# A change to a kernel

A Trainium2 kernel in Tile. Each change is traced through the code before it is run; then its result is given, and at the end why.

## The inputs

The reference program's inputs, by name, type and shape:

~~~text
x: float32 [2, 128, 64, 64]
L0_conv_ln1_w: float32 [128]
L0_conv_w_qkv: float32 [640, 128]
L0_conv_w_dw: float32 [640, 1, 3, 3]
L0_conv_temperature: float32 [4, 1, 1]
L0_conv_w_po: float32 [128, 128]
L0_conv_ln2_w: float32 [128]
L0_conv_w_proj: float32 [128, 128]
L0_conv_b_proj: float32 [128]
L1_conv_w2: float32 [128, 128, 1, 3]
L1_conv_p6w: float32 [1, 128, 7, 1]
L1_conv_w7: float32 [128, 1, 1, 5]
L1_conv_w8: float32 [128, 1, 5, 5]
L1_conv_p9w: float32 [1, 1, 7, 128]
L2_conv_kr_w: float32 [32, 32, 64, 33]
L2_conv_kr_x: float32 [32, 32, 64, 33]
L2_conv_kr_y: float32 [32, 32, 64, 33]
L2_conv_kr_z: float32 [32, 32, 64, 33]
L2_conv_ki_w: float32 [32, 32, 64, 33]
L2_conv_ki_x: float32 [32, 32, 64, 33]
L2_conv_ki_y: float32 [32, 32, 64, 33]
L2_conv_ki_z: float32 [32, 32, 64, 33]
L3_conv_wq: float32 [128, 128]
L3_conv_bq: float32 [128]
L3_conv_wk: float32 [128, 128]
L3_conv_bk: float32 [128]
L3_conv_wv: float32 [128, 128]
L3_conv_bv: float32 [128]
~~~

## The kernel

This version passes the check below. Parts that the changes do not touch are left out, as marked.

~~~python
import math
from contextlib import ExitStack, contextmanager
import numpy as np
import concourse.bass as bass
import concourse.tile as tile
from concourse import mybir
from concourse._compat import with_exitstack
F32 = mybir.dt.float32
AF = mybir.ActivationFunctionType
ALU = mybir.AluOpType
AX = mybir.AxisListType
PSUM = bass.MemoryType.PSUM
B, C, H, W = 2, 128, 64, 64
S = H * W
CH = 512
NCH = S // CH
ROWS = CH // W
NQT = S // 128
FW = W // 2 + 1
# ... lines 20 to 54 left out
    second = dict(k)
# ... lines 56 to 66 left out
def _packed(blocks):
    where, at, parts = {}, 0, []
# ... lines 69 to 86 left out
    for n, _ in enumerate(main):
        if n % every == every - 1:
            next(side, None)
    for _ in side:
        pass
def _group_stats(nc, pool, psum_tile, x, cst, eps_t):
    st = pool.tile([128, NCH, 6], F32, tag="gn_st", name="gn_st")
# ... lines 94 to 99 left out
    mean = pool.tile([128, 1], F32, tag="gn_mean", name="gn_mean")
# ... lines 101 to 109 left out
    rstd = pool.tile([128, 1], F32, tag="gn_rstd", name="gn_rstd")
# ... lines 111 to 129 left out
                ps = ps_pool.tile([128, 2, CH], F32, tag="sp", name="ps_max")
# ... lines 131 to 143 left out
        pt = ps_pool.tile([128, 2, CH], F32, tag="sp", name="ps_maxt")
# ... lines 145 to 150 left out
def _attn_pass(nc, p_pool, ps_pool, acc_pool, blocks, q, k, values, hs, d, nh, done):
    waiting = []
    acc = [None]
    def multiply(qb, kt, p, w):
        if kt == 0 and p == 0:
            acc[0] = acc_pool.tile([128, CH], F32, tag="acc", name="ps_acc")
        for jj in range(2):
            r = hs * (p + jj)
            nc.tensor.matmul(
                acc[0][r : r + hs, :],
                values(kt, p + jj),
                w[:, jj, :],
                start=(kt == 0),
                stop=(kt == NQT - 1),
            )
        if kt == NQT - 1 and p + 2 == nh:
            done(qb, acc[0])
    for qb in range(NCH):
        qm = blocks[qb % len(blocks)]
        _own_rows(nc, qm, q, slice(qb * CH, (qb + 1) * CH), hs, d + 1, nh)
        for kt in range(NQT):
            for p in range(0, nh, 2):
                ps = ps_pool.tile([128, 2, CH], F32, tag="sp", name="ps_s")
# ... lines 174 to 181 left out
                w = p_pool.tile([128, 2, CH], F32, tag="weights", name="weights")
                nc.scalar.activation(w, ps, AF.Exp)
                waiting.append((qb, kt, p, w))
                if len(waiting) > 1:
                    multiply(*waiting.pop(0))
                yield
    for x in waiting:
# ... lines 189 to 191 left out
def _layer0_general(ctx, tc, X, a, cst, eps5):
    nc = tc.nc
    HS, D, NH = 64, 32, 2
    one = ctx.enter_context(tc.tile_pool(name="l0_one", bufs=1))
    small = ctx.enter_context(tc.tile_pool(name="l0_small", bufs=2))
    spp = ctx.enter_context(tc.tile_pool(name="l0_sp", bufs=3, space=PSUM))
    accp = ctx.enter_context(tc.tile_pool(name="l0_acc", bufs=2, space=PSUM))
    def sp():
        return spp.tile([128, 2, CH], F32, tag="sp", name="ps_sp")
    def acc():
        return accp.tile([128, CH], F32, tag="acc", name="ps_acc")
# ... lines 203 to 216 left out
    with tc.tile_pool(name="l0_w", bufs=2) as wp:
# ... lines 218 to 225 left out
    vt = one.tile([128, NQT, 2, 3, 32], F32, name="vt")
# ... lines 227 to 239 left out
        nc.tensor.matmul(pv, cst["mean"], sq, start=True, stop=True)
# ... lines 241 to 246 left out
        ps = acc()
# ... lines 248 to 257 left out
    def top(t):
# ... lines 259 to 266 left out
    for b in range(B):
        x = X[:, b, :]
        with tc.tile_pool(name="l0_xn", bufs=1) as xp, tc.tile_pool(name="l0_ch", bufs=5) as cp:
            mean, rstd = _group_stats(nc, small, acc, x, cst, eps5)
# ... lines 271 to 384 left out
        with tc.tile_pool(name="l0_p", bufs=3) as pp, tc.tile_pool(name="l0_fin", bufs=5) as cp:
            q_blocks = _zero_blocks(nc, cp, 2, NH, CH, "q_block")
            def attend(t):
                def values(kt, j):
                    return vt[:, kt, t, j : j + 2, :].rearrange("p a d -> p (a d)")
                def done(qb, ac):
                    cols = slice(qb * CH, (qb + 1) * CH)
                    rec = cp.tile([128, CH], F32, tag="ch", name="rec")
                    for j in range(NH):
                        r = HS * j + 32 * (1 - j)
                        nc.scalar.copy(rec[32 * j : 32 * j + 32, :], ac[r : r + 32, :])
                    nc.vector.reciprocal(rec[0:64, :], rec[0:64, :])
                    o1 = cp.tile([128, CH], F32, tag="ch", name="o1")
                    rows = slice(64 * t, 64 * t + 64)
                    for j in range(NH):
                        h = 32 * (2 * t + j)
                        r = HS * j + 32 * j
                        nc.vector.tensor_mul(
                            o1[h : h + 32, :], ac[r : r + 32, :], rec[32 * j : 32 * j + 32, :]
                        )
                    nc.vector.tensor_add(o[rows, cols], o[rows, cols], o1[rows, :])
                return _attn_pass(
                    nc, pp, spp, accp, q_blocks, qs[t], ks[t], values, HS, D, NH, done
                )
# ... lines 409 to 423 left out
def _skewed(first, second, n, depth=1):
    waiting = []
    for i in range(n + depth):
        if i < n:
            waiting.append((i, first(i)))
        if i >= depth:
            second(*waiting.pop(0))
# ... lines 431 to 441 left out
def _layer1(ctx, tc, X, a, cst, here=None, there=None, consts=None):
    nc = tc.nc
    ctx.enter_context(_in_order(tc))
    one = ctx.enter_context(tc.tile_pool(name="l1_one", bufs=1))
    two = ctx.enter_context(tc.tile_pool(name="l1_two", bufs=2))
# ... lines 447 to 454 left out
    mhalf = one.tile([128, 1], F32, name="mhalf")
# ... lines 456 to 458 left out
    def prepared():
        nc.vector.tensor_scalar_mul(p6, p6, -1.0 / (math.sqrt(S) * math.sqrt(7 * C)))
        nc.vector.tensor_scalar_mul(d7, ident, w7[:, 2:3])
        fold = one.tile([128, 32], F32, name="fold")
        nc.vector.tensor_reduce(fold, ident.rearrange("p (j i) -> p i j", j=4), AX.X, ALU.add)
        for t, (w, s) in enumerate(ON_TILES):
            nc.vector.tensor_scalar_mul(dg[:, t, :], fold, (w7, w8)[w][:, s : s + 1])
    GP, TW = W + 8, W + 4
    def convolved(b, g, t2):
        x = X[:, b, :]
        xi = x.rearrange("p (h w) -> p h w", w=W)
        if here is not None:
            st = here[:, b]
        else:
            st = two.tile([128, 2], F32, tag="st", name="st")
# ... lines 474 to 505 left out
    def columns(g, xt):
# ... lines 507 to 523 left out
        for c in range(NCH):
            now, gw = gw, gathered(c + 1) if c + 1 < NCH else None
# ... lines 526 to 554 left out
    def on_tiles(g, t2, n):
        ps = [bank() for _ in range(4)]
        for t, (w, s) in enumerate(ON_TILES):
            for c in range(4):
                h0 = n * H // 2 + c * ROWS
                for r in range(4):
                    rows, to = slice(32 * r, 32 * r + 32), slice(32 * c, 32 * c + 32)
# ... lines 562 to 580 left out
    def weights(t3, swapped):
        t9 = two.tile([128, 7, C], F32, name="t9")
        for k in range(7):
            got = t3[:, 6 - k, :] if k > 2 else swapped[:, k * C : (k + 1) * C]
# ... lines 585 to 590 left out
        ps = bank()
# ... lines 592 to 600 left out
    def added(b, lo, x):
        to = X[:, b, lo : lo + x.free_size()]
        nc.vector.tensor_add(to, x, to)
    def some(gen, n):
        for _ in range(n):
# ... lines 606 to 618 left out
        for _ in range(NCH + 1):
# ... lines 620 to 626 left out
    ready = []
    for b in range(B):
        for c in range(NCH):
# ... lines 630 to 634 left out
            ready = [(b, c * CH, ps)]
# ... lines 636 to 639 left out
        if there is not None and b == 0:
            for x in ready:
                added(*x)
            ready = []
# ... lines 644 to 647 left out
PAIRS = (FW + 1) // 2
SIGN2 = ((1, -1, -1, -1), (1, 1, 1, -1), (1, -1, 1, 1), (1, 1, -1, 1))
def _weights_by_rows(nc, pool, a):
    tiles = {}
    for kb in range(BLOCKS2):
        for mirror in (False, True):
            lo = H - 4 - 4 * kb if mirror else 4 * kb + 1
            for part in "ri":
                name = f"w2_{part}{2 * kb + mirror}"
                t = pool.tile([128, 32, NF], F32, tag=name, name=name)
                for p in range(4):
                    array = a[f"L2_conv_k{part}_{'wxyz'[p]}"]
                    at, r0 = 0, lo
                    if lo == FH - 1:
                        nc.sync.dma_start(t[32 * p : 32 * p + 32, :, :FW], array[:, :, 0, :])
                        at, r0 = FW, lo + 1
# ... lines 664 to 670 left out
def _layer2(ctx, tc, X, weights, cst, src, here=None, there=None, beside=None):
    nc = tc.nc
    ctx.enter_context(_in_order(tc))
    one = ctx.enter_context(tc.tile_pool(name="l2_one", bufs=1))
    mhalf = one.tile([128, 1], F32, name="mhalf")
# ... lines 676 to 688 left out
    with tc.tile_pool(name="l2_a", bufs=3) as ap, tc.tile_pool(
        name="l2_aps", bufs=4, space=PSUM
    ) as aps:
# ... lines 692 to 701 left out
        st = here
        if st is None:
            st = ap.tile([128, 2], F32, tag="st", name="st")
            for _ in stats(0, st):
                pass
        for b in range(B):
# ... lines 708 to 711 left out
            if b + 1 < B:
                st = ap.tile([128, 2], F32, tag="st", name="st")
# ... lines 714 to 734 left out
                py = aps.tile([128, CH], F32, tag="py", name="ps_py")
# ... lines 736 to 749 left out
    two = ctx.enter_context(tc.tile_pool(name="l2_two", bufs=2))
    with tc.tile_pool(name="l2_e", bufs=4) as ep, tc.tile_pool(
        name="l2_ps", bufs=2, space=PSUM
    ) as psp, tc.tile_pool(name="l2_pz", bufs=1, space=PSUM) as pzp:
# ... lines 754 to 779 left out
        def placed(kb, m, got, image, e, scalar):
            row = (m - 1) % 4
            s, row = (1, 3 - row) if image else (0, row)
            def copied(r, p, n=1):
                to = slice(32 * p, 32 * p + 32 * n)
# ... lines 785 to 801 left out
        def together(*gens):
            gens = list(gens)
# ... lines 804 to 824 left out
        def products(ws, e, pz):
            z = two.tile([128, PAIRS, 2, 4, 16], F32, name="z", bufs=1)
            zf = z.rearrange("p j n a x -> p (j n a x)")
            for j in range(PAIRS):
                last = j == PAIRS - 1
# ... lines 830 to 877 left out
        def back(kb, direct, image):
            for b in range(B):
                pq = bank()
                m0 = 4 * kb + 1
                for j in range(4):
                    ends = m0 + j == FH - 1
                    to = pq[:, j * 128 : (j + 1) * 128]
# ... lines 885 to 895 left out
        def chain(*gens):
            for g in gens:
                yield from g
        def alongside(main, side, steps):
            done = 0
# ... lines 901 to 914 left out
        before, later = None, []
        for kb in range(BLOCKS2):
            direct, image = [], []
            e, es = es, [None, None]
            nxt = spectra(kb + 1) if kb + 1 < BLOCKS2 else []
            side, n = [], 0
            if nxt:
                side.append(rows_in(kb + 1, nxt[:2], (1, 0), es))
# ... lines 923 to 929 left out
            alongside(products(rows_of_weights(kb, False), e[0], pzs[0]), chain(*side), n)
            side, n = [turned(pzs[0], direct)], 4
            if nxt:
                side = later + [rows_in(kb + 1, nxt[2:], (1, 0), es)] + side
                n += 8 + 8 * len(later)
                later = []
            alongside(products(rows_of_weights(kb, True), e[1], pzs[1]), chain(*side), n)
            before = (direct, image)
        for _ in chain(turned(pzs[1], before[1]), back(BLOCKS2 - 1, *before)):
            pass
    if beside:
        beside()
    with tc.tile_pool(name="l2_c", bufs=3) as cp, tc.tile_pool(
        name="l2_cps", bufs=4, space=PSUM
    ) as cps:
        for b in range(B):
            xi = X[:, b, :].rearrange("p (h w) -> p h w", w=W)
            def turned_back(i):
# ... lines 948 to 955 left out
                for _ in range(2):
                    next(steps, None)
# ... lines 958 to 960 left out
            def added(i, zt):
                po = cps.tile([128, CH], F32, tag="po", name="ps_po")
                for n in range(4):
                    cols = slice(n * 128, (n + 1) * 128)
# ... lines 965 to 967 left out
            steps = iter(())
            if there is not None and b == 1:
                steps = _stats_steps(
# ... lines 971 to 975 left out
                    mhalf,
# ... lines 977 to 980 left out
def _layer3_general(ctx, tc, X, a, cst, src, out, eps5):
# ... lines 982 to 984 left out
    one = ctx.enter_context(tc.tile_pool(name="l3_one", bufs=1))
    qkp = ctx.enter_context(tc.tile_pool(name="l3_qk", bufs=2))
    two = ctx.enter_context(tc.tile_pool(name="l3_two", bufs=2))
    pp = ctx.enter_context(tc.tile_pool(name="l3_p", bufs=3))
    spp = ctx.enter_context(tc.tile_pool(name="l3_sp", bufs=3, space=PSUM))
# ... lines 990 to 992 left out
    def sp():
        return spp.tile([128, 2, CH], F32, tag="sp", name="ps_sp")
# ... lines 995 to 1005 left out
    nc.sync.dma_start(bv, a["L3_conv_bv"].to_broadcast([128, 192]))
    max_blocks = _zero_blocks(nc, one, 3, NH, 128, "max_block")
    q_blocks = _zero_blocks(nc, one, 2, NH, CH, "q_block")
    def normalized(b):
        x = X[:, b, :]
        mean, rstd = _group_stats(nc, two, lambda: sp()[:, 0, :], x, cst, eps5)
        g = one.tile([128, S], F32, tag="g", name="g")
        for c in range(NCH):
            cols = slice(c * CH, (c + 1) * CH)
            _normalized(nc, g[:, cols], x[:, cols], mean, rstd)
        return g
    def queries_keys(g, t):
        q = qkp.tile([128, S], F32, tag="q", name="q")
        k = qkp.tile([128, S], F32, tag="k", name="k")
        for c in range(NCH):
            cols = slice(c * CH, (c + 1) * CH)
            ps = sp()
# ... lines 1023 to 1029 left out
    def all_values(g):
        vt = one.tile([128, NQT, 4, 3, 16], F32, tag="vt", name="vt")
        for kt in range(0, NQT, 4):
            ps = sp()
            for i in range(4):
                got = ps[:, i // 2, (i % 2) * 192 : (i % 2 + 1) * 192]
                nc.tensor.matmul(
                    got, g[:, (kt + i) * 128 : (kt + i + 1) * 128], wv, start=True, stop=True
                )
            for i in range(4):
                got = ps[:, i // 2, (i % 2) * 192 : (i % 2 + 1) * 192]
                to = vt[:, kt + i].rearrange("p g a d -> p (g a d)")
                nc.vector.tensor_add(to, got, bv)
        return vt
    def attend(b, t, q, k, vt):
        rows = slice(64 * t, 64 * t + 64)
        def values(kt, j):
            i = j % 2
            return vt[:, kt, 2 * t + j // 2, i : i + 2, :].rearrange("p a d -> p (a d)")
        def done(qb, ac):
            cols = slice(qb * CH, (qb + 1) * CH)
            u = two.tile([128, CH], F32, tag="ch", name="u", bufs=4)
            nc.vector.tensor_copy(u, ac)
            ps = sp()
            nc.tensor.matmul(ps[rows, 0, :], k3["sel_out"], u, start=True, stop=True)
            nc.tensor.matmul(ps[rows, 1, :], k3["sel_sum"], u, start=True, stop=True)
            rec = two.tile([128, CH], F32, tag="ch", name="rec", bufs=4)
            nc.vector.reciprocal(rec[rows, :], ps[rows, 1, :])
            o = two.tile([128, CH], F32, tag="ch", name="o", bufs=4)
            nc.vector.tensor_mul(o[rows, :], ps[rows, 0, :], rec[rows, :])
            nc.vector.tensor_add(o[rows, :], o[rows, :], X[rows, b, cols])
            nc.sync.dma_start(out[b, rows, cols], o[rows, :])
        return _attn_pass(
            nc, pp, spp, accp, q_blocks, q, k, values, HS, D, NH, done
        )
    def top(q, k):
        return _max_pass(nc, two, spp, ident, max_blocks, q, k, HS, D, NH)
    g = normalized(0)
    qk = [queries_keys(g, 0)]
    for _ in top(*qk[0]):
        pass
    for b in range(B):
        vt = all_values(g)
        qk.append(queries_keys(g, 1))
        _weave(attend(b, 0, *qk[-2], vt), top(*qk[-1]), 1)
        if b + 1 < B:
            g = normalized(b + 1)
            qk.append(queries_keys(g, 0))
            _weave(attend(b, 1, *qk[-2], vt), top(*qk[-1]), 1)
        else:
            for _ in attend(b, 1, *qk[-1], vt):
                pass
LIMIT = 60.0
SUMMED = (8, 8, 8, 8)
F32R = mybir.dt.float32r
I32 = mybir.dt.int32
EXP_SCALE = 2.0**23 / math.log(2.0)
EXP_BIAS = -0.056912465706070565 * 2.0**23
EXP_TERMS = (
    -0.05306617170572281,
    1.286389708518982,
    0.8973912596702576,
    0.7359788417816162,
# ... lines 1093 to 1099 stand in the diff
    for (kt, p), at in BY_VECTOR.items():
        if p == pair:
            order.insert(at, kt)
    return order
ORDER = [_order(p) for p in range(2)]
ENGINES = (
    mybir.EngineType.PE,
    mybir.EngineType.DVE,
    mybir.EngineType.Activation,
# ... lines 1109 to 1111 left out
def _in_order(tc):
    block = tc.nc.cur_bb.bb.instructions
    start, last = len(block), {}
    yield
    for i in block[start:]:
        if i.engine in ENGINES:
            if i.engine in last:
                tc.add_manual_dep(
                    i,
                    last[i.engine],
# ... lines 1122 to 1126 left out
            last[i.engine] = i.name
# ... lines 1128 to 1139 left out
def _attn_four(nc, p_pool, ps_pool, q, k, multiply):
    waiting = []
    for qb in range(NCH):
        for kt in range(NQT):
            ps = [ps_pool.tile([128, 2, CH], F32, tag="sp", name="ps_s") for _ in range(2)]
            for j in range(4):
                rows = slice(32 * j, 32 * j + 32)
                for half in range(2):
                    to = slice(64 * half, 64 * half + 64)
                    nc.tensor.matmul(
                        ps[j // 2][to, j % 2, :],
                        k[rows, kt * 128 + 64 * half : kt * 128 + 64 * half + 64],
                        q[rows, qb * CH : (qb + 1) * CH],
# ... lines 1153 to 1155 left out
            w = p_pool.tile([128, 4, CH], F32, tag="weights", name="weights")
            for p in range(2):
                nc.scalar.activation(w[:, 2 * p : 2 * p + 2, :], ps[p], AF.Exp)
            waiting.append((qb, kt, w))
            if len(waiting) > 1:
                multiply(*waiting.pop(0))
            yield
    for x in waiting:
        multiply(*x)
# ... lines 1165 to 1171 left out
def _power(nc, pool, out, x, least, add, exponent):
    nc.vector.tensor_scalar(out, x, least, add, ALU.max, ALU.add)
    nc.gpsimd.tensor_tensor(out, out, exponent.to_broadcast(list(out.shape)), ALU.pow)
def _stats_steps(nc, pool, psum_tile, x, cst, mhalf, got):
    st = pool.tile([128, NCH, 6], F32, tag="gn_st", name="gn_st")
    for c in range(NCH):
        nc.vector.bn_stats(st[:, c, :], x[:, c * CH : (c + 1) * CH])
        yield
    mv = pool.tile([128, 2], F32, tag="gn_mv", name="gn_mv")
    nc.vector.bn_aggr(mv, st)
    yield
    pm = psum_tile()
    nc.tensor.matmul(pm[:, 0:1], cst["group"], mv[:, 0:1], start=True, stop=True)
    mean = got[:, 0:1]
    nc.vector.tensor_copy(mean, pm[:, 0:1])
    d = pool.tile([128, 1], F32, tag="gn_d", name="gn_d")
    nc.vector.tensor_sub(d, mv[:, 0:1], mean)
    e = pool.tile([128, 1], F32, tag="gn_e", name="gn_e")
    nc.vector.scalar_tensor_tensor(e, d, d, mv[:, 1:2], ALU.mult, ALU.add)
    yield
    pv = psum_tile()
    nc.tensor.matmul(pv[:, 0:1], cst["group"], e, start=True, stop=True)
    _power(nc, pool, got[:, 1:2], pv[:, 0:1], 0.0, 1e-5, mhalf)
    yield
def _group_stats_pow(nc, pool, psum_tile, x, cst, mhalf):
    got = pool.tile([128, 2], F32, tag="gn_got", name="gn_got")
    for _ in _stats_steps(nc, pool, psum_tile, x, cst, mhalf, got):
        pass
    return got[:, 0:1], got[:, 1:2]
@with_exitstack
def _layer0(ctx, tc, X, a, cst, worst, there, dram):
    nc = tc.nc
    one = ctx.enter_context(tc.tile_pool(name="f0_one", bufs=1))
    small = ctx.enter_context(tc.tile_pool(name="f0_small", bufs=2))
    cp = ctx.enter_context(tc.tile_pool(name="f0_ch", bufs=2))
    spp = ctx.enter_context(tc.tile_pool(name="f0_sp", bufs=3, space=PSUM))
    accp = ctx.enter_context(tc.tile_pool(name="f0_acc", bufs=1, space=PSUM))
    def sp():
        return spp.tile([128, 2, CH], F32, tag="sp", name="ps_sp")
    def acc(n):
        return accp.tile([128, CH], F32, tag=f"acc{n}", name=f"ps_acc{n}")
    ident = cst["ident"]
    mhalf = one.tile([128, 1], F32, name="mhalf")
    nc.vector.memset(mhalf, -0.5)
# ... lines 1216 to 1224 left out
    q1 = one.tile([128, S], F32, name="q1")
# ... lines 1226 to 1228 left out
    for h in range(4):
        nc.sync.dma_start(
            temp[32 * h : 32 * h + 32, :], a["L0_conv_temperature"][h].to_broadcast([32, 1])
# ... lines 1232 to 1235 left out
    k1 = one.tile([128, S], F32, name="k1")
    v = one.tile([128, S], F32, name="v")
    vt = one.tile([128, NQT, C], F32, name="vt")
    xn = one.tile([128, S], F32, name="xn")
    def inverse_norm(ss, name):
        n = small.tile([128, 1], F32, tag=name, name=name)
        nc.vector.tensor_reduce(n, ss, AX.X, ALU.add)
        _power(nc, small, n, n, 1e-24, 0.0, mhalf)
        return n
    def spread(y):
        st = small.tile([128, 4, 6], F32, tag="ln_st", name="ln_st")
        mv = small.tile([128, 4, 2], F32, tag="ln_mv", name="ln_mv")
        for t in range(4):
            nc.vector.bn_stats(st[:, t, :], y[:, t, :])
        for t in range(4):
            nc.vector.bn_aggr(mv[:, t, :], st[:, t, :])
        r = small.tile([128, 4], F32, tag="ln_r", name="ln_r")
        _power(nc, small, r, mv[:, :, 1], 0.0, 1e-5, mhalf)
        return r
    def scaled(y, r):
        out = cp.tile([128, 4, C], F32, tag="y", name="y")
        nc.vector.tensor_mul(out, y, r.unsqueeze(2).to_broadcast([128, 4, C]))
        return out
    def normalize(b):
        x = X[:, b, :]
        mean, rstd = _group_stats_pow(nc, small, lambda: sp()[:, 0, :], x, cst, mhalf)
        shift = small.tile([128, 1], F32, tag="gn_shift", name="gn_shift")
        nc.vector.scalar_tensor_tensor(shift, mean, -1.0, rstd, ALU.mult, ALU.mult)
        yield
        turned, r, y = {}, {}, {}
        for c in range(NCH + 3):
            if c < NCH:
                g = cp.tile([128, CH], F32, tag="g", name="g", bufs=1)
                nc.scalar.activation(
                    g, x[:, c * CH : (c + 1) * CH], AF.Identity, bias=shift, scale=rstd
                )
            if c >= 3:
                ps = sp()[:, 0, :]
# ... lines 1274 to 1292 left out
    def pointwise(pad, grp, half):
# ... lines 1294 to 1297 left out
        first, to = (0, 1) if half == 0 else (H // 2 - 1, 0)
# ... lines 1299 to 1315 left out
    def depthwise(grp, pad):
        ps = [sp() for _ in range(2)]
        for t in range(9):
            for c in range(4):
                for r in range(4):
                    rows, to = slice(32 * r, 32 * r + 32), slice(32 * c, 32 * c + 32)
# ... lines 1322 to 1392 left out
    def convolutions(pool, b, before):
# ... lines 1394 to 1403 left out
        for n, (grp, half) in enumerate(order):
            ps = depthwise(grp, frames.pop(0))
            following = iter(())
            if n + 2 < len(order):
                frames.append(frame(pool))
                following = pointwise(frames[-1], *order[n + 2])
# ... lines 1410 to 1417 left out
            else:
# ... lines 1419 to 1423 left out
                for i in range(2):
                    at = 2 * half + i
# ... lines 1426 to 1463 left out
        ps = sp()
# ... lines 1465 to 1486 left out
        nc.vector.tensor_reduce(nm, lg, AX.X, ALU.max, negate=True)
        yield
        sm = small.tile([128, 1], F32, tag="sm2", name="sm2")
        nc.scalar.activation(lg, lg, AF.Exp, bias=nm, accum_out=sm)
# ... lines 1491 to 1508 left out
    def attention(pool, side):
        ac = [None, None]
        parts, pending, used = [None], [], {}
        places = [(n, i) for n, size in enumerate(SUMMED) for i in range(size)]
# ... lines 1513 to 1516 left out
        def sums():
            while pending:
                qb, n, w = pending.pop(0)
# ... lines 1520 to 1522 left out
                if n == len(SUMMED) - 1:
# ... lines 1524 to 1532 left out
                    nc.vector.tensor_mul(q1[:, cols], used.pop(qb), q1[:, cols])
        def multiply(qb, kt, w):
            if kt == 0:
                ac[0] = acc(0)
            four(0, lambda rows: vt[:, kt, rows], w, kt == 0, kt == NQT - 1)
            if kt == NQT - 1:
                used[qb] = pool.tile([128, CH], F32, tag="used", name="used", bufs=2)
                nc.scalar.copy(used[qb], ac[0])
            n, i = places[kt]
            if i == 3:
                sums()
            if i == 0:
                parts[0] = w
            else:
                t = parts[0]
                if i == 1:
                    parts[0] = pool.tile([128, 4, CH], F32, tag="sums", name="sums", bufs=2)
                nc.vector.tensor_add(
                    parts[0].rearrange("p j c -> p (j c)"),
                    t.rearrange("p j c -> p (j c)"),
                    w.rearrange("p j c -> p (j c)"),
                )
            if i == SUMMED[n] - 1:
                pending.append((qb, n, parts[0]))
        _weave(_attn_four(nc, pool, spp, q1, k1, multiply), side, 4)
        sums()
    def finish(b, w2):
        x = X[:, b, :]
        stats = []
        if b == B - 1:
            stats = [_stats_steps(nc, small, lambda: acc(1), x, cst, mhalf, there[:, b])]
        ps, r, y, yn = {}, {}, {}, {}
        for c in range(NCH + 3):
            if 2 <= c < NCH + 2:
                pt = sp()[:, 0, :]
# ... lines 1568 to 1571 left out
            if c >= 3:
                pz = acc(0)
                nc.tensor.matmul(pz, w_pr, yn[c - 3], start=True, stop=True)
            if c < NCH:
                ps[c] = sp()[:, 0, :].rearrange("p (t c) -> p t c", t=4)
                for t in range(4):
                    tok = slice(c * CH + t * 128, c * CH + (t + 1) * 128)
                    nc.tensor.matmul(ps[c][:, t, :], q1[:, tok], w_po, start=True, stop=False)
                    nc.tensor.matmul(ps[c][:, t, :], v[:, tok], w2, start=False, stop=True)
            if 1 <= c < NCH + 1:
                y[c - 1] = scaled(ps[c - 1], r[c - 1])
            if c >= 3:
                cols = slice((c - 3) * CH, (c - 2) * CH)
                nc.vector.scalar_tensor_tensor(x[:, cols], pz, b_pr, x[:, cols], ALU.add, ALU.add)
            if c < NCH:
                r[c] = spread(ps[c])
            if c >= 3:
                for i in stats:
                    next(i)
            yield
        for _ in range(4):
            for i in stats:
                next(i, None)
    def run(gen):
        for _ in gen:
            pass
    def chain(*gens):
        for g in gens:
            yield from g
    for b in range(1, B):
        _input(nc, X, a, b)
    with _in_order(tc):
        first = normalize(0)
        next(first)
        next(first)
        fold = one.tile([128, 4, 32], F32, name="fold")
        nc.vector.tensor_reduce(
            fold[:, 0, :], ident.rearrange("p (j i) -> p i j", j=4), AX.X, ALU.add
        )
        nc.vector.tensor_copy(fold[:, 1:, :], fold[:, 0:1, :].to_broadcast([128, 3, 32]))
        diag = one.tile([128, 5, 9, 32], F32, name="diag")
        wd = one.tile([128, 45], F32, name="wd")
        pw = acc(0)
# ... lines 1615 to 1617 left out
        nc.vector.tensor_mul(
            diag.rearrange("p g t i -> p (g t) i"),
            wd.unsqueeze(2).to_broadcast([128, 45, 32]),
            fold[:, 0:1, :].to_broadcast([128, 45, 32]),
# ... lines 1622 to 1624 left out
        run(first)
    before = iter(())
    for b in range(B):
        w2 = small.tile([128, 128], F32, tag="w2", name="w2")
        with tc.tile_pool(name="f0_conv", bufs=1) as pool, _in_order(tc):
# ... lines 1630 to 1634 left out
        if b + 1 < B:
            side.append(normalize(b + 1))
        if b:
            side.append(
                _stats_steps(
                    nc,
                    small,
                    lambda: sp()[:, 0, :],
                    X[:, b - 1, :],
                    cst,
                    mhalf,
# ... lines 1646 to 1648 left out
        with tc.tile_pool(name="f0_p", bufs=4) as pool:
            attention(pool, chain(*side))
        before = finish(b, w2)
    with _in_order(tc):
        run(before)
    return rows_of_weights
def _layer3_inputs(nc, pool, raw, a, src):
# ... lines 1656 to 1661 left out
    for n, p in enumerate("qk"):
        w = raw.tile([128, 2 * 128], F32, name=f"w_{p}")
        nc.sync.dma_start(w, a[f"L3_conv_w{p}"].rearrange("p t m -> p (t m)"))
        l3["loaded"].append(w.rearrange("p (t j s i) -> p t j s i", t=2, s=2, i=16))
# ... lines 1666 to 1673 left out
    nc.sync.dma_start(l3["b_v"], a["L3_conv_bv"].to_broadcast([128, 192]))
# ... lines 1675 to 1688 left out
def _layer3(ctx, tc, X, l3, cst, out, worst, here):
# ... lines 1690 to 1693 left out
    one = ctx.enter_context(tc.tile_pool(name="f3_one", bufs=1))
    two = ctx.enter_context(tc.tile_pool(name="f3_two", bufs=2))
    pp = ctx.enter_context(tc.tile_pool(name="f3_p", bufs=12))
    spp = ctx.enter_context(tc.tile_pool(name="f3_sp", bufs=3, space=PSUM))
    accp = ctx.enter_context(tc.tile_pool(name="f3_acc", bufs=2, space=PSUM))
    def acc():
        return accp.tile([128, CH], F32, tag="acc", name="ps_acc")
    upper, sign, lower = l3["upper"], l3["sign"], l3["lower"]
    w_qk, b_qk, w_v, b_v = (l3[n] for n in ("w_qk", "b_qk", "w_v", "b_v"))
    mhalf = one.tile([128, 1], F32, name="mhalf")
    nc.vector.memset(mhalf, -0.5)
    head_sum = _all_ones_blocks(nc, one)
# ... lines 1706 to 1718 stand in the diff
        )
        wv = two.tile([128, 192], F32, tag="wv", name="wv", bufs=1)
        nc.vector.tensor_scalar_mul(wv, w_v, rstd)
        means = two.tile([128, 128], F32, tag="means", name="means", bufs=1)
        nc.vector.tensor_copy(means, mean.to_broadcast([128, 128]))
        ps = acc()
        for t in range(2):
            nc.tensor.matmul(ps[:, t : t + 1], wqk[:, t, :], mean, start=True, stop=True)
        both = two.tile([128, 2], F32, tag="both", name="both", bufs=1)
        nc.vector.tensor_sub(both, b_qk, ps[:, :2])
        bqk = two.tile([128, 3, 2], F32, tag="bqk", name="bqk", bufs=1)
        nc.vector.stream_shuffle(bqk[:, 0, :], both, OF_Q)
        nc.vector.stream_shuffle(bqk[:, 1, :], both, OF_K)
        nc.vector.tensor_scalar_mul(bqk[:, 2, :], bqk[:, 1, :], upper)
        ps = acc()
        nc.tensor.matmul(ps[:, :192], means, wv, start=True, stop=True)
        bv = two.tile([128, 192], F32, tag="bv", name="bv", bufs=1)
# ... lines 1736 to 1743 stand in the diff
        ps = acc()
        nc.tensor.matmul(ps, wqk[:, t, :], X[:, b, cols], start=True, stop=True)
        qq = two.tile([128, CH], F32, tag="qq", name="qq", bufs=1)
        nc.vector.stream_shuffle(qq, ps, OF_Q)
        kk = two.tile([128, CH], F32, tag="kk", name="kk", bufs=1)
        nc.vector.stream_shuffle(kk, ps, OF_K)
        yield
        hi = two.tile([128, CH], F32R, tag="hi", name="hi", bufs=1)
        if idle:
            nc.scalar.activation(hi, kk, AF.Identity, bias=bk)
            nc.scalar.activation(kk, kk, AF.Identity, bias=bk2, scale=upper)
            nc.scalar.activation(q[c][0], qq, AF.Identity, bias=bq)
        else:
            nc.vector.tensor_scalar_add(hi, kk, bk)
            nc.vector.tensor_scalar(kk, kk, bk, upper, ALU.add, ALU.mult)
            nc.vector.tensor_scalar_add(q[c][0], qq, bq)
        yield
        nc.vector.scalar_tensor_tensor(k[:, cols], hi, sign, kk, ALU.mult, ALU.add)
        nc.vector.scalar_tensor_tensor(q[c][1], qq, bq, q[c][0], ALU.add, ALU.subtract)
        yield
        for n, x in enumerate((q[c][0], k[:, cols])):
            nc.vector.tensor_reduce(
                top[:, n, c : c + 1], x, AX.X, ALU.max, apply_absolute_value=True
            )
        yield
    def values(b, t, f, vt):
        _, wv, _, bv = f
        for kt in range(0, NQT, 4):
            ps = acc()
            for i in range(4):
                nc.tensor.matmul(
                    ps[:, i * 96 : (i + 1) * 96],
                    X[:, b, (kt + i) * 128 : (kt + i + 1) * 128],
                    wv[:, t * 96 : (t + 1) * 96],
                    start=True,
                    stop=True,
                )
            nc.vector.tensor_add(
                vt[:, kt : kt + 4].rearrange("p k g a d -> p k (g a d)"),
                ps[:, :384].rearrange("p (k m) -> p k m", m=96),
# ... lines 1784 to 1797 stand in the diff
        i = two.tile([128, 2 * CH], I32, tag="exp_i", name="exp_i", bufs=1)
        nc.vector.tensor_scalar(
            i, ps.rearrange("p j c -> p (j c)"), EXP_SCALE, EXP_BIAS, ALU.mult, ALU.add
        )
        yield
        m = two.tile([128, 2 * CH], I32, tag="exp_m", name="exp_m", bufs=1)
        nc.vector.tensor_scalar(
            m, i, 0x7FFFFF, 0x3E800000, ALU.bitwise_and, ALU.bitwise_or
        )
        nc.vector.tensor_scalar(
            i, i, 0x7F800000, 0x40000000, ALU.bitwise_and, ALU.bitwise_xor
        )
        yield
        m, power = m.bitcast(F32), i.bitcast(F32)
        z = two.tile([128, 2 * CH], F32, tag="exp_z", name="exp_z", bufs=1)
        x = m
        for n in EXP_TERMS[:-1]:
            nc.vector.scalar_tensor_tensor(z, x, n, m, ALU.add, ALU.mult)
            x = z
            yield
        w = pp.tile([128, 2, CH], F32, tag="weights", name="weights")
        nc.vector.scalar_tensor_tensor(
            w.rearrange("p j c -> p (j c)"), z, EXP_TERMS[-1], power, ALU.add, ALU.mult
# ... lines 1821 to 1898 stand in the diff
            for g in list(gens):
                if next(g, gens) is gens:
# ... lines 1901 to 1964 stand in the diff
        nc.sync.dma_start(X[:, b, cols], a["x"][b, :, cols])
def _inputs(tc, keep, a):
    nc = tc.nc
    X = keep.tile([128, B, S], F32, name="X")
    _input(nc, X, a, 0)
    cst = _load_consts(nc, keep, a["consts0"], 0)
    eps5 = keep.tile([128, 1], F32, name="eps5")
    nc.vector.memset(eps5, 1e-5)
    return X, cst, eps5
@with_exitstack
def _general(ctx, tc, a, out):
    dram = ctx.enter_context(tc.tile_pool(name="g_dram", bufs=1, space=bass.MemoryType.DRAM))
    keep = ctx.enter_context(tc.tile_pool(name="g_keep", bufs=1))
    X, cst, eps5 = _inputs(tc, keep, a)
# ... lines 1979 to 1985 left out
def kernel_body(ctx, tc, a, out):
# ... lines 1987 to 1990 left out
    with tc.tile_pool(name="keep", bufs=1) as keep:
        X, cst, eps5 = _inputs(tc, keep, a)
        worst = keep.tile([128, 1 + 2 * B], F32, name="worst")
        st = keep.tile([128, B + 2, 2], F32, name="st")
        rows_of_weights = _layer0(tc, X, a, cst, worst, st[:, :B], dram)
        with tc.tile_pool(name="late", bufs=1) as late:
            with tc.tile_pool(name="raw", bufs=1) as raw:
                with tc.tile_pool(name="l1_in", bufs=1) as l1_in:
                    consts = _layer1_inputs(nc, l1_in, a)
                    l3 = _layer3_inputs(nc, late, raw, a, a["consts2"])
                    _layer1(tc, X, a, cst, st[:, :B], st[:, B], consts)
                _layer2(
# ... lines 2003 to 2007 left out
                    st[:, B],
                    st[:, B + 1],
                    lambda: _layer3_weights(nc, l3),
                )
            _layer3(tc, X, l3, cst, out, worst, st[:, B + 1])
        with tc.tile_pool(name="flag_ps", bufs=1, space=PSUM) as fp:
            most = keep.tile([128, 1], F32, name="most")
            nc.vector.tensor_reduce(most, worst, AX.X, ALU.max)
            pt = fp.tile([1, 128], F32, name="ps_most")
            nc.tensor.transpose(pt, most, cst["ident"])
            top = keep.tile([1, 1], F32, name="top")
            nc.vector.tensor_reduce(top, pt, AX.X, ALU.max)
            nc.vector.tensor_scalar(within, top, LIMIT, None, ALU.is_le)
# ... lines 2021 to 2023 left out
def _laid_out(inputs):
    get = {k: np.asarray(v) for k, v in inputs.items()}
    a = {"x": get["x"].reshape(B, C, S)}
# ... lines 2027 to 2037 left out
    for part in "ri":
        for n in "wxyz":
            a[f"L2_conv_k{part}_{n}"] = get[f"L2_conv_k{part}_{n}"]
# ... lines 2041 to 2053 left out
    for i, (array, _) in enumerate(_CONSTS):
        a[f"consts{i}"] = array
    return {k: np.ascontiguousarray(v) for k, v in a.items()}
def kernel(**inputs):
    import concourse.bacc as bacc
    from concourse.bass_utils import run_bass_kernel_spmd
# ... lines 2060 to 2066 left out
    out = nc.dram_tensor("out", (B, C, S), F32, kind="ExternalOutput").ap()
# ... lines 2068 to 2071 left out
~~~

## The check

Each version is built for the chip and then run in the instruction-level simulator with its race detector on. The run must end, and the outputs must be finite and agree with the reference within bounds. A version can fail by a data race, a semaphore race, a deadlock, NaN or inf, wrong values, a read of memory that it has not written, or a refusal by the build. The simulator fills memory that was never written with NaN and refuses most reads of bytes that still belong to an earlier tile. Tile gives a tile its slot at its first write; tiles of one tag take their slots in the order in which the code first writes them, while other ready work may be reordered; a deadlock over slots is found when the kernel is built.

## Change 1, to the kernel above

~~~diff
--- before.py
+++ after.py
@@ -1093,7 +1093,7 @@
     0.25916776061058044,
 )
 LAG = 3
-SIDE = (6, 10, 14, 20, 24, 28)
+SIDE = (6, 9, 13, 16, 20, 23, 27, 30)
 BY_VECTOR = {(4, 0): 10, (11, 1): 17, (18, 0): 24, (25, 1): 31}
 def _order(pair):
     order = [kt for kt in range(NQT) if (kt, pair) not in BY_VECTOR]
@@ -1706,13 +1706,8 @@
     residual = [one.tile([128, CH], F32, name=f"residual{i}") for i in range(2)]
     for r in residual:
         nc.gpsimd.memset(r, 0.0)
-    def folded(b, got):
-        x = X[:, b, :]
-        if b:
-            mean, rstd = _group_stats_pow(nc, two, acc, x, cst, mhalf)
-        else:
-            mean, rstd = here[:, 0:1], here[:, 1:2]
-        yield
+    def folded(b, st, got):
+        mean, rstd = st[:, 0:1], st[:, 1:2]
         wqk = two.tile([128, 2, 128], F32, tag="wqk", name="wqk", bufs=1)
         nc.vector.tensor_scalar_mul(
             wqk.rearrange("p t m -> p (t m)"), w_qk.rearrange("p t j n i -> p (t j n i)"), rstd
@@ -1736,8 +1731,9 @@
         nc.vector.tensor_sub(bv, b_v, ps[:, :192])
         got[:] = [wqk, wv, bqk, bv]
         yield
-    def queries_and_keys(b, t, f, q, k, top, c, idle):
-        wqk, _, bqk, _ = f
+    def queries_and_keys(g, c, idle):
+        b, t, q, k, top = g.b, g.t, g.q, g.k, g.top
+        wqk, _, bqk, _ = g.f
         bq, bk, bk2 = (bqk[:, n, t : t + 1] for n in range(3))
         cols = slice(c * CH, (c + 1) * CH)
         q[c] = [one.tile([128, CH], F32R, tag=f"q{n}_{c}", name=f"q{n}") for n in range(2)]
@@ -1784,14 +1780,14 @@
                 bv[:, t * 96 : (t + 1) * 96].unsqueeze(1).to_broadcast([128, 4, 96]),
             )
             yield
-    def bound(b, t, top):
+    def bound(g):
         m = two.tile([128, 2], F32, tag="m", name="m")
-        nc.vector.tensor_reduce(m, top, AX.X, ALU.max)
+        nc.vector.tensor_reduce(m, g.top, AX.X, ALU.max)
         mm = two.tile([128, 1], F32, tag="mm", name="mm")
         nc.vector.scalar_tensor_tensor(mm, m[:, 0:1], lower, m[:, 1:2], ALU.mult, ALU.mult)
         ps = acc()
         nc.tensor.matmul(ps[:, 0:1], head_sum, mm, start=True, stop=True)
-        n = 1 + 2 * b + t
+        n = 1 + 2 * g.b + g.t
         nc.vector.tensor_scalar_mul(worst[:, n : n + 1], ps[:, 0:1], 1.02)
         yield
     def exponentials(ps, out):
@@ -1821,78 +1817,74 @@
         )
         out.append(w)
         yield
-    def attend(b, t, q, k, vt, early):
-        ac, got, chain = [None], {}, [iter(())]
-        def scores(qb, kt):
-            ps = [spp.tile([128, 2, CH], F32, tag="sp", name="ps_s") for _ in range(2)]
-            for n in range(2):
-                for j in range(4):
-                    rows = slice(32 * j, 32 * j + 32)
-                    nc.tensor.matmul(
-                        ps[j // 2][:, j % 2, :],
-                        k[rows, kt * 128 : (kt + 1) * 128],
-                        q[qb][n][rows, :],
-                        start=(n == 0),
-                        stop=(n == 1),
-                    )
-            for p in range(2):
-                got[qb, kt, p] = w = []
-                if (kt, p) in BY_VECTOR:
-                    chain[0] = exponentials(ps[p], w)
-                    next(chain[0])
-                else:
-                    w.append(pp.tile([128, 2, CH], F32, tag="weights", name="weights"))
-                    nc.scalar.activation(w[0], ps[p], AF.Exp)
-        def multiply(qb, at):
-            if at == 0:
-                ac[0] = acc()
-            for j in range(4):
-                i, kt = j % 2, ORDER[j // 2][at]
-                (w,) = got[qb, kt, j // 2]
-                nc.tensor.matmul(
-                    ac[0][32 * j : 32 * j + 32, :],
-                    vt[:, kt, j // 2, i : i + 2, :].rearrange("p a d -> p (a d)"),
-                    w[:, i, :],
-                    start=(at == 0),
-                    stop=(at == NQT - 1),
-                )
-            if at == NQT - 1:
-                done(qb, ac[0])
-        def done(qb, ps):
-            cols = slice(qb * CH, (qb + 1) * CH)
-            places = [
-                (slice(32 * j + 16 * (j % 2), 32 * j + 16 * (j % 2) + 16),
-                 slice(64 * t + 16 * j, 64 * t + 16 * j + 16))
-                for j in range(4)
-            ]
-            xs = residual[qb % 2]
-            for to, rows in places:
-                nc.sync.dma_start(xs[to, :], X[rows, b, cols])
-            z = two.tile([128, CH // 32, 32], F32, tag="z", name="z", bufs=1)
-            flat = z.rearrange("p n i -> p (n i)")
-            nc.vector.transpose(flat, ps)
-            r = two.tile([128, CH // 32], F32, tag="r", name="r")
+    class Group:
+        def __init__(self, b, t, f, idle=0):
+            self.b, self.t, self.f, self.q, self.ac = b, t, f, {}, None
+            self.k = two.tile([128, S], F32R, tag="k", name="k")
+            self.vt = two.tile([128, NQT, 2, 3, 16], F32, tag="vt", name="vt")
+            self.top = two.tile([128, 2, NCH], F32, tag="top", name="top")
+            self.keys = [queries_and_keys(self, c, c < idle) for c in range(NCH)]
+            self.values = values(b, t, f, self.vt)
+            self.weights = {}
+    chain = [iter(())]
+    def scores(g, qb, kt):
+        ps = [spp.tile([128, 2, CH], F32, tag="sp", name="ps_s") for _ in range(2)]
+        for n in range(2):
             for j in range(4):
                 rows = slice(32 * j, 32 * j + 32)
-                nc.vector.reciprocal(r[rows, :], z[rows, :, 16 * (1 - j % 2)])
-            nc.vector.tensor_mul(z, z, r.unsqueeze(2).to_broadcast([128, CH // 32, 32]))
-            u = two.tile([128, CH], F32, tag="u", name="u", bufs=1)
-            nc.vector.transpose(u, flat)
-            nc.vector.tensor_add(u, u, xs)
-            for at, rows in places:
-                nc.sync.dma_start(out[b, rows, cols], u[at, :])
-        for n in range(NCH * NQT + LAG):
-            qb, kt = divmod(n, NQT)
-            over = True
-            if qb < NCH:
-                if kt % 2 == 0:
-                    over = next(early, early) is early
-                next(chain[0], None)
-                scores(qb, kt)
-            if n >= LAG:
-                multiply(*divmod(n - LAG, NQT))
-            if qb < NCH:
-                yield qb, kt, over
+                nc.tensor.matmul(
+                    ps[j // 2][:, j % 2, :],
+                    g.k[rows, kt * 128 : (kt + 1) * 128],
+                    g.q[qb][n][rows, :],
+                    start=(n == 0),
+                    stop=(n == 1),
+                )
+        for p in range(2):
+            g.weights[qb, kt, p] = w = []
+            if (kt, p) in BY_VECTOR:
+                chain[0] = exponentials(ps[p], w)
+                next(chain[0])
+            else:
+                w.append(pp.tile([128, 2, CH], F32, tag="weights", name="weights"))
+                nc.scalar.activation(w[0], ps[p], AF.Exp)
+    def multiply(g, qb, at):
+        if at == 0:
+            g.ac = acc()
+        for j in range(4):
+            i, kt = j % 2, ORDER[j // 2][at]
+            (w,) = g.weights[qb, kt, j // 2]
+            nc.tensor.matmul(
+                g.ac[32 * j : 32 * j + 32, :],
+                g.vt[:, kt, j // 2, i : i + 2, :].rearrange("p a d -> p (a d)"),
+                w[:, i, :],
+                start=(at == 0),
+                stop=(at == NQT - 1),
+            )
+        if at == NQT - 1:
+            done(g.b, g.t, qb, g.ac)
+    def done(b, t, qb, ps):
+        cols = slice(qb * CH, (qb + 1) * CH)
+        places = [
+            (slice(32 * j + 16 * (j % 2), 32 * j + 16 * (j % 2) + 16),
+             slice(64 * t + 16 * j, 64 * t + 16 * j + 16))
+            for j in range(4)
+        ]
+        xs = residual[qb % 2]
+        for to, rows in places:
+            nc.sync.dma_start(xs[to, :], X[rows, b, cols])
+        z = two.tile([128, CH // 32, 32], F32, tag="z", name="z", bufs=1)
+        flat = z.rearrange("p n i -> p (n i)")
+        nc.vector.transpose(flat, ps)
+        r = two.tile([128, CH // 32], F32, tag="r", name="r")
+        for j in range(4):
+            rows = slice(32 * j, 32 * j + 32)
+            nc.vector.reciprocal(r[rows, :], z[rows, :, 16 * (1 - j % 2)])
+        nc.vector.tensor_mul(z, z, r.unsqueeze(2).to_broadcast([128, CH // 32, 32]))
+        u = two.tile([128, CH], F32, tag="u", name="u", bufs=1)
+        nc.vector.transpose(u, flat)
+        nc.vector.tensor_add(u, u, xs)
+        for at, rows in places:
+            nc.sync.dma_start(out[b, rows, cols], u[at, :])
     def in_turn(*gens):
         gens = list(gens)
         while gens:
@@ -1901,64 +1893,77 @@
                     gens.remove(g)
                 else:
                     yield
-    def prepared(b, t, f, idle):
-        q = {}
-        k = two.tile([128, S], F32R, tag="k", name="k")
-        vt = two.tile([128, NQT, 2, 3, 16], F32, tag="vt", name="vt")
-        top = two.tile([128, 2, NCH], F32, tag="top", name="top")
-        keys = [queries_and_keys(b, t, f, q, k, top, c, c < idle) for c in range(NCH)]
-        return (b, t, q, k, vt), keys, values(b, t, f, vt), bound(b, t, top)
-    def run(gen):
-        for _ in gen:
-            pass
-    def chained(*gens):
-        for g in gens:
-            yield from g
     def in_pieces(gen, n):
         while True:
             for _ in range(n):
                 if next(gen, gen) is gen:
                     return
             yield
+    def chained(*gens):
+        for g in gens:
+            yield from g
+    def run(gen):
+        for _ in gen:
+            pass
+    waiting = []
+    def attended(g, early, others, following):
+        after = None
+        for n in range(NCH * NQT):
+            qb, kt = divmod(n, NQT)
+            over = True
+            if kt % 2 == 0:
+                over = next(early, early) is early
+            next(chain[0], None)
+            scores(g, qb, kt)
+            waiting.append((g, qb, kt))
+            if len(waiting) > LAG:
+                multiply(*waiting.pop(0))
+            if not over or kt not in SIDE:
+                continue
+            at = SIDE.index(kt)
+            if qb == 0 or following is None:
+                next(others, None)
+                continue
+            if after is None:
+                run(others)
+                after, others = following()
+            if at % 2 == 0:
+                next(after.keys[qb - 1])
+            else:
+                next(others, None)
+        if after:
+            for x in (*after.keys[:-1], others):
+                run(x)
+        return after
     f = []
-    run(folded(0, f))
-    now, keys, vals, last = prepared(0, 0, f, 2)
+    run(folded(0, here, f))
+    g = Group(0, 0, f, 2)
     for c in range(2):
-        run(keys[c])
-        next(vals)
-    early = in_turn(in_pieces(chained(*keys[2:]), 4), vals)
-    for b, t in ((b, t) for b in range(B) for t in range(2)):
-        others, ready, nxt = last, [], None
-        if (b, t) != (B - 1, 1):
-            if t:
+        run(g.keys[c])
+        next(g.values)
+    early = in_turn(in_pieces(chained(*g.keys[2:]), 4), g.values)
+    second = two.tile([128, 2], F32, tag="second", name="second", bufs=1)
+    for b in range(B):
+        for t in range(2):
+            others, following = bound(g), None
+            if t == 0:
+                def following():
+                    x = Group(b, 1, f)
+                    more = iter(())
+                    if b + 1 < B:
+                        more = _stats_steps(nc, two, acc, X[:, b + 1, :], cst, mhalf, second)
+                    return x, chained(x.values, more)
+            elif b + 1 < B:
                 f = []
-                others = chained(last, folded(b + 1, f))
-            to = (b + t, 1 - t)
-        for qb, kt, over in attend(*now, early):
-            if not over:
-                continue
-            if kt in SIDE:
-                n = SIDE.index(kt)
-                if (b, t) == (B - 1, 1):
-                    next(others, None)
-                    continue
-                if qb == 0:
-                    next(others, None)
-                    continue
-                if nxt is None:
-                    run(others)
-                    nxt, keys, vals, last = prepared(*to, f, 0)
-                if n < 4:
-                    next(keys[qb - 1])
-                else:
-                    next(vals, None)
-        run(others)
-        if nxt:
-            for key in keys[:-1]:
-                run(key)
-            run(vals)
-            early = in_pieces(keys[-1], 1)
-            now = nxt
+                others = chained(others, folded(b + 1, second, f))
+                def following():
+                    x = Group(b + 1, 0, f)
+                    return x, x.values
+            g = attended(g, early, others, following)
+            if g:
+                early = in_pieces(g.keys[-1], 1)
+    for x in waiting:
+        multiply(*x)
 def _input(nc, X, a, b):
     for i in range(4):
         cols = slice(i * (S // 4), (i + 1) * (S // 4))
~~~

### Trace

1. Hunks in order.
- `SIDE` grows from 6 to 8 slots per qb: 6, 9, 13, 16, 20, 23, 27, 30.
- `folded` takes `st` and loses the statistics and its first yield; tags wqk, wv, means, both, bqk, bv, all bufs=1.
- `queries_and_keys` reads from `g`; tags `q{n}_{c}` in `one` (bufs=1).
- `bound` reads `g.top`; PSUM tag acc (bufs=2).
- `attend` splits into `Group`, `scores`, `multiply`, `done`; tags k, vt, top (bufs=2), sp (bufs=3), weights (bufs=12); `chain` becomes shared.
- Driver: `waiting` is shared across groups; new tile `second` [128, 2]; batch 1 statistics move into group (0,0); keys step when `at % 2 == 0`.

2. Slots per qb. Even `at` gives kt 6, 13, 20, 27 for keys; odd `at` gives kt 9, 16, 23, 30 for `others`. Can `next(after.keys[qb - 1])`, which has no default, raise? `queries_and_keys` shows four yields and gets exactly four calls in each qb 1..7, for keys[0..6]. The fourth call emits the top reduces and stops at the last yield. No StopIteration.

3. The `over` flag at odd kt. `over = True` is reset every trip and `early` advances only at even kt, so kt 9, 13, 23, 27 count as over even while `early` runs. In group (0,0), `early` is `in_turn` of 24 key steps in pieces of 4 (6 yields) and the remaining values (6 new steps, kt 8..28 blocks). That is 12 yields, at even kt 0..22. The key pieces alternate with values: keys[2] at kt 0, keys[3] at kt 4, keys[4] at kt 8, keys[5] at 12, keys[6] at 16, keys[7] at 20. Lines 1897-1900 partly hide `in_turn`, but its round-robin is visible in `for g in list(gens)`.

4. What runs at those slots in qb 0 of group (0,0)? kt 6: `over` is False, skipped. kt 9: `over` is True, `9 in SIDE`, `qb == 0`, so `next(others, None)` runs, and `others` is `bound(g)`. Its first line is `nc.vector.tensor_reduce(m, g.top, AX.X, ALU.max)` over the whole [128, 2, 8] tile. Writers of `top` are `tensor_reduce(top[:, n, c : c + 1], ...)` in the fourth step of each key generator. By kt 9 keys 0, 1 (run up front), 2, 3 and 4 have been emitted. Columns c = 5, 6, 7 are written at kt 12, 16, 20, after the read in trace order. In the old code all SIDE values were even, so `if not over: continue` held `bound` back until kt 24 or later; the odd slots remove that guard. The reduce reads 6 floats per partition of `top` that this tile has not written. The later writes are ordered after the read as write-after-read, so this holds on every schedule.

5. Which kind of fault is it? `top` has its slot from the first write in keys[0]. The pool `f3_two` opens after layers 0 to 2 have used and released most of SBUF (l2 pools, raw, l1_in, f0 pools). The unwritten bytes most likely still belong to an earlier tile, and the simulator refuses such a read. If the bytes were never written they hold NaN, and `top` feeds `m`, `mm`, `worst[:, 1]` and the `within` flag; the use of that flag lies in lines left out. Either way the first event is the read of unwritten bytes.

6. Later groups. `early = in_pieces(g.keys[-1], 1)` steps at kt 0, 2, 4, 6 and ends at kt 8. The top write for c = 7 comes at kt 6, before the slot at kt 9 runs `bound`. These groups are covered.

7. Keys needed by scores in group (0,0). `scores` at kt reads `k[:, kt*128...]`, chunk kt // 4. Chunk 2 is needed at kt 8 and is written at kt 0; chunk 7 at kt 28, written at kt 20. Values block 8 arrives at kt 2. Each is written before use.

8. Tags `q{n}_{c}` with one slot. keys[qb-1] writes `q[c][0]` in its second step, at kt 13 of qb, after all scores of qb-1 were emitted. keys[7] of the next group runs in that group's qb 0, after the last scores of the old group. No slot cycle.

9. PSUM acc, two slots, across the group boundary. Three multiplies of the old group stay in `waiting` and are emitted at n = 0, 1, 2 of the new group. At n = 0 `early` takes one acc for keys[7], released by the two shuffles; the old `g.ac` holds the other. At n = 3 `g.ac = acc()` finds a free slot. `_stats_steps` takes `pm` and `pv` each within one step with its reader in the same step, so the side work holds one slot briefly.

10. `second`. Written by `tensor_copy(mean, pm)` and `_power` in `_stats_steps`. `others` has 28 slots over qb 1..7; values take 8 and statistics 11. It is read in `folded(1, second, f)` during group (0,1), later. Written before read.

11. bufs=1 tags in `folded(1)`. In group (0,1) qb 0: kt 6 skipped, kt 9 `bound`, kt 13 `folded`. Old wqk and bqk are last read by keys[7] at kt 0..4; wv and bv by values already drained. The middle of `folded` is printed with one yield at the end, so `got[:]` fills the new `f` at kt 13, before `Group(1, 0, f)` at qb 1. Group (0,1) kept the old list object, since `f = []` rebinds. Safe.

12. Tags k and vt, bufs=2. Group (1,0) writes k and vt in group (0,1) from qb 1, when group (0,0)'s last multiplies (n = 0..2) are long emitted. Two groups are live at most.

13. Exponential chain. The last vector case is kt 25, needing 8 steps: the first at kt 25, six at kt 26..31, and the final step at kt 0 of the next qb. Its multiply is at position 31, emitted at n = 2 of the next qb or group, where the shared `chain` has advanced. For the last group, qb 7: the tail `for x in waiting: multiply(*x)` does not advance `chain`. Count the yields: one after `i`, one after `m`, four for `EXP_TERMS[:-1]` (five terms), one final: 7 steps. First at kt 25, then 26..31 gives six more, 7 in all. The figure of 8 was wrong; `w` is appended at kt 31, as the old loop also required.

14. Weighing. Slots, `second` and generator counts close. One fault is certain: at qb 0, kt 9 of group (0,0), `bound` reduces `g.top` before columns 5 to 7 are written. The forecast is a refused read of unwritten or stale bytes.

Verdict before the run: it reads memory that it has not written, or goes out of bounds (chance of passing: 7 in 100).

### Result

The version read memory that it had not written, or went out of bounds.

~~~text
RuntimeError: Attempt to read data for sbuf tensor top_19110 (id: 1213) accessed memory that's potentially conflicting with
  - w_ri_18676 (line 684, id: 1175)
~~~

## Trying a fix

Step 4 found it: `bound` at kt 9 reads `g.top`, the message's `top_19110` (id 1213), before columns 5 to 7 exist. Their bytes still belong to `w_ri_18676` (line 684, id 1175). `over` must keep its last even-kt answer through odd trips, which no slot list guarantees.

~~~diff
--- before.py
+++ after.py
@@ -1908,8 +1908,7 @@
     waiting = []
     def attended(g, early, others, following):
-        after = None
+        after, over = None, False
         for n in range(NCH * NQT):
             qb, kt = divmod(n, NQT)
-            over = True
             if kt % 2 == 0:
                 over = next(early, early) is early
~~~

In group (0,0) `early` yields at even kt 0 to 22 and ends at 24, so `bound` first runs at kt 27, after all eight `top` columns. Later groups end `early` at kt 8 and keep kt 9. Seven key generators still get four slots each in qb 1 to 7. Shared `waiting` across groups and the single-slot `wqk` were hidden behind this fault, but their order counts out clean. Chance of passing: 87 in 100.

The patched version passed the check.

The pass confirms the repair in the simulator; the patched version was not run on a chip. The patch cures the fault. It gives up only side slots kt 9, 13 and 23 of qb 0 in group (0,0). "`over` must keep its last even-kt answer" is too strong: an all-even `SIDE`, as before the change, also guarantees that `bound` waits for `early`.

## Why change 1 failed

The rule stands in the check, and the message reports a breach of it: most reads of bytes that still belong to an earlier tile are refused. The kernel before the change also had `over = True` in `attend`; its all-even `SIDE` held `bound` until kt 24 in group (0,0).

On a chip (not run) `worst[:, 1:2]` would be built partly from leftover bytes; whether the output suffers depends on the use of `within`, which is not printed.

The trace in hindsight. Step 4, built on the schedule of step 3, decided it, and its counts hold. One false figure: step 13 says "needing 8 steps"; `exponentials` has 1 + 1 + 4 + 1 = 7, as the same step then corrects. Step 3 lists kt 27 among the slots that count as over "even while `early` runs", but in group (0,0) `early` ends at kt 24. It is also wrong that lines 1897-1900 partly hide `in_turn`: the diff and the lines printed between its hunks show all of it, and its round-robin is as the step reads it. Step 5 guessed that the bytes belonged to an earlier tile and left the use of `within` open. The message settles the first doubt, so the read was refused before any NaN. The trace named no second fault, and the pass of the patched version in the simulator shows none.

To carry over. When a change moves the slots at which side work is interleaved, check on which trips the guarding flag is actually recomputed. Then list which columns of a piecewise-written tile exist at the first slot that can emit its whole-tile reader.
